# PSUM bank placement of the layer-0 output transposes and the residual read that follows them

A Trainium2 kernel in raw Bass, reviewed for correctness before it was run.

## The reference

~~~python
import numpy as np
import jax
import jax.numpy as jnp
def _softmax(x, axis=-1):
    return jax.nn.softmax(x, axis=axis)
def _gelu(x):
    return jax.nn.gelu(x, approximate=True)
def _silu(x):
    return jax.nn.silu(x)
def _sigmoid(x):
    return jax.nn.sigmoid(x)
def _layernorm(x, axis=-1, eps=1e-05):
    m = jnp.mean(x, axis=axis, keepdims=True)
    v = jnp.var(x, axis=axis, keepdims=True)
    return (x - m) / jnp.sqrt(v + eps)
def _scatter_add(tgt, idx, src, axis=0):
    return tgt.at[idx].add(src)
def _segment_sum(src, seg, n):
    return jax.ops.segment_sum(src, seg, n)
kernel_name = 'mk_adj_preln_d2_adj_r2_f9196b'
def setup_inputs(seed: int=0):
    np.random.seed(seed)
    _w = jnp.asarray
    def _rec_inputs():
        import jax
        import jax.numpy as jnp
        _gk = jax.random.key(seed)
        x = 7.22e-05 + 1 * jax.random.normal(jax.random.fold_in(_gk, 1), (64, 128, 128), jnp.float32)
        _a = jax.random.bernoulli(jax.random.fold_in(_gk, 2), 0.03125, (64, 128, 128))
        _a = jnp.logical_or(_a, jnp.swapaxes(_a, -1, -2))
        _a = jnp.logical_or(_a, jnp.eye(128, dtype=bool))
        _af = _a.astype(jnp.float32)
        adj = _af
        return (x, adj)
    x, adj = _rec_inputs()
    def _L0_gnn_setup():
        import jax, jax.numpy as jnp
        import numpy as np
        from jax import lax
        DIM = 128
        EPS = 1e-05
        def _bn(h, g, b, m, v):
            scale = g / jnp.sqrt(v + EPS)
            return h * scale[None, :, None] + (b - m * scale)[None, :, None]
        def _conv1d(h, w, pad):
            return lax.conv_general_dilated(h, w, window_strides=(1,), padding=[(pad, pad)], dimension_numbers=('NCH', 'OIH', 'NCH'))
        key = jax.random.key(seed)
        ks = jax.random.split(key, 16)
        bs, n, d = (16, 1024, DIM)
        s = 0.05
        return {'x': jax.random.normal(ks[0], (bs, n, d), jnp.float32), 'mask': jnp.ones((bs, n, n), jnp.float32), 'w_se': jax.random.normal(ks[1], (3, d), jnp.float32) * s, 'b_se': jnp.zeros((3,), jnp.float32), 'conv1_w': jax.random.normal(ks[2], (d, d, 1), jnp.float32) * s, 'bn1_g': jnp.ones((d,), jnp.float32), 'bn1_b': jnp.zeros((d,), jnp.float32), 'bn1_m': jnp.zeros((d,), jnp.float32), 'bn1_v': jnp.ones((d,), jnp.float32), 'conv2_w': jax.random.normal(ks[3], (d, d, 17), jnp.float32) * s, 'bn2_g': jnp.ones((d,), jnp.float32), 'bn2_b': jnp.zeros((d,), jnp.float32), 'bn2_m': jnp.zeros((d,), jnp.float32), 'bn2_v': jnp.ones((d,), jnp.float32), 'w_msg': jax.random.normal(ks[4], (d, d), jnp.float32) * s, 'b_msg': jnp.zeros((d,), jnp.float32), 'w_ih': jax.random.normal(ks[5], (3 * d, 2 * d), jnp.float32) * s, 'b_ih': jnp.zeros((3 * d,), jnp.float32), 'w_hh': jax.random.normal(ks[6], (3 * d, d), jnp.float32) * s, 'b_hh': jnp.zeros((3 * d,), jnp.float32)}
    _L0_gnn_all = _L0_gnn_setup()
    _L0_gnn_in = {k: v for k, v in _L0_gnn_all.items() if k in ('w_se', 'b_se', 'conv1_w', 'bn1_g', 'bn1_b', 'bn1_m', 'bn1_v', 'conv2_w', 'bn2_g', 'bn2_b', 'bn2_m', 'bn2_v', 'w_msg', 'b_msg', 'w_ih', 'b_ih', 'w_hh', 'b_hh')}
    del _L0_gnn_all
    def _L1_gnn_setup():
        import jax, jax.numpy as jnp
        import numpy as np
        key = jax.random.key(seed)
        k1, k2, k3, k4 = jax.random.split(key, 4)
        B, N, F_in, F_out = (8, 1024, 128, 128)
        x = jax.random.normal(k1, (B, N, F_in), dtype=jnp.float32)
        adj = jax.random.uniform(k2, (B, N, N), dtype=jnp.float32)
        stdv = 1.0 / np.sqrt(F_out)
        weight = jax.random.uniform(k3, (F_in, F_out), dtype=jnp.float32, minval=-stdv, maxval=stdv)
        bias = jax.random.uniform(k4, (F_out,), dtype=jnp.float32, minval=-stdv, maxval=stdv)
        return {'x': x, 'adj': adj, 'weight': weight, 'bias': bias}
    _L1_gnn_all = _L1_gnn_setup()
    _L1_gnn_in = {k: v for k, v in _L1_gnn_all.items() if k in ('weight', 'bias')}
    del _L1_gnn_all
    return {'x': x, 'adj': adj, 'L0_gnn_w_se': _L0_gnn_in['w_se'], 'L0_gnn_b_se': _L0_gnn_in['b_se'], 'L0_gnn_conv1_w': _L0_gnn_in['conv1_w'], 'L0_gnn_bn1_g': _L0_gnn_in['bn1_g'], 'L0_gnn_bn1_b': _L0_gnn_in['bn1_b'], 'L0_gnn_bn1_m': _L0_gnn_in['bn1_m'], 'L0_gnn_bn1_v': _L0_gnn_in['bn1_v'], 'L0_gnn_conv2_w': _L0_gnn_in['conv2_w'], 'L0_gnn_bn2_g': _L0_gnn_in['bn2_g'], 'L0_gnn_bn2_b': _L0_gnn_in['bn2_b'], 'L0_gnn_bn2_m': _L0_gnn_in['bn2_m'], 'L0_gnn_bn2_v': _L0_gnn_in['bn2_v'], 'L0_gnn_w_msg': _L0_gnn_in['w_msg'], 'L0_gnn_b_msg': _L0_gnn_in['b_msg'], 'L0_gnn_w_ih': _L0_gnn_in['w_ih'], 'L0_gnn_b_ih': _L0_gnn_in['b_ih'], 'L0_gnn_w_hh': _L0_gnn_in['w_hh'], 'L0_gnn_b_hh': _L0_gnn_in['b_hh'], 'L1_gnn_weight': _L1_gnn_in['weight'], 'L1_gnn_bias': _L1_gnn_in['bias']}
def reference(x, adj, L0_gnn_w_se, L0_gnn_b_se, L0_gnn_conv1_w, L0_gnn_bn1_g, L0_gnn_bn1_b, L0_gnn_bn1_m, L0_gnn_bn1_v, L0_gnn_conv2_w, L0_gnn_bn2_g, L0_gnn_bn2_b, L0_gnn_bn2_m, L0_gnn_bn2_v, L0_gnn_w_msg, L0_gnn_b_msg, L0_gnn_w_ih, L0_gnn_b_ih, L0_gnn_w_hh, L0_gnn_b_hh, L1_gnn_weight, L1_gnn_bias):
    import jax
    import jax.numpy as jnp
    def _L0_gnn_ref(x, mask, w_se, b_se, conv1_w, bn1_g, bn1_b, bn1_m, bn1_v, conv2_w, bn2_g, bn2_b, bn2_m, bn2_v, w_msg, b_msg, w_ih, b_ih, w_hh, b_hh):
        import jax, jax.numpy as jnp
        import numpy as np
        from jax import lax
        DIM = 128
        EPS = 1e-05
        def _bn(h, g, b, m, v):
            scale = g / jnp.sqrt(v + EPS)
            return h * scale[None, :, None] + (b - m * scale)[None, :, None]
        def _conv1d(h, w, pad):
            return lax.conv_general_dilated(h, w, window_strides=(1,), padding=[(pad, pad)], dimension_numbers=('NCH', 'OIH', 'NCH'))
        d = x.shape[-1]
        xc = jnp.transpose(x, (0, 2, 1))
        h = _bn(_conv1d(xc, conv1_w, 0), bn1_g, bn1_b, bn1_m, bn1_v)
        h = jax.nn.relu(h)
        h = _bn(_conv1d(h, conv2_w, 8), bn2_g, bn2_b, bn2_m, bn2_v)
        x_conv = jnp.transpose(jax.nn.relu(h + xc), (0, 2, 1))
        s = x @ w_se.T + b_se
        sq = jnp.sum(s * s, axis=-1)
        dist = sq[:, :, None] + sq[:, None, :] - 2.0 * jnp.einsum('bnd,bmd->bnm', s, s)
        A = jnp.exp(-dist) * mask
        msg = jax.nn.relu(x @ w_msg.T + b_msg)
        x_nmp = jnp.einsum('bnm,bmd->bnd', A, msg)
        x_in = jnp.concatenate([x_conv, x_nmp], axis=-1)
        gi = x_in @ w_ih.T + b_ih
        gh = x @ w_hh.T + b_hh
        gi_r, gi_z, gi_n = (gi[..., :d], gi[..., d:2 * d], gi[..., 2 * d:])
        gh_r, gh_z, gh_n = (gh[..., :d], gh[..., d:2 * d], gh[..., 2 * d:])
        r = jax.nn.sigmoid(gi_r + gh_r)
        z = jax.nn.sigmoid(gi_z + gh_z)
        nn_ = jnp.tanh(gi_n + r * gh_n)
        return (1.0 - z) * nn_ + z * x
    def _L1_gnn_ref(x, adj, weight, bias):
        import jax, jax.numpy as jnp
        import numpy as np
        support = jnp.einsum('bni,io->bno', x, weight)
        out = jnp.einsum('bnm,bmo->bno', adj, support)
        return out + bias
    h = jnp.maximum(_layernorm(x, axis=-1), 0.0)
    x = x + _L0_gnn_ref(h, adj, L0_gnn_w_se, L0_gnn_b_se, L0_gnn_conv1_w, L0_gnn_bn1_g, L0_gnn_bn1_b, L0_gnn_bn1_m, L0_gnn_bn1_v, L0_gnn_conv2_w, L0_gnn_bn2_g, L0_gnn_bn2_b, L0_gnn_bn2_m, L0_gnn_bn2_v, L0_gnn_w_msg, L0_gnn_b_msg, L0_gnn_w_ih, L0_gnn_b_ih, L0_gnn_w_hh, L0_gnn_b_hh)
    h = jnp.maximum(_layernorm(x, axis=-1), 0.0)
    x = x + _L1_gnn_ref(h, adj, L1_gnn_weight, L1_gnn_bias)
    return x
_drawn_inputs = setup_inputs
def setup_inputs(seed=0):
    import zlib
    import numpy as np
    out = dict(_drawn_inputs(seed))
    spreads = {'L0_gnn_b_se': (0.0, 0.8),
     'L0_gnn_bn1_g': (1.0, 0.6),
     'L0_gnn_bn1_b': (0.0, 0.404),
     'L0_gnn_bn1_m': (0.0, 0.412),
     'L0_gnn_bn1_v': (1.0, 0.6),
     'L0_gnn_bn2_g': (1.0, 0.6),
     'L0_gnn_bn2_b': (0.0, 0.532),
     'L0_gnn_bn2_m': (0.0, 0.519),
     'L0_gnn_bn2_v': (1.0, 0.6),
     'L0_gnn_b_msg': (0.0, 0.1),
     'L0_gnn_b_ih': (0.0, 0.1),
     'L0_gnn_b_hh': (0.0, 0.323)}
    factors = {'L1_gnn_bias': 2.957}
    for name, (base, spread) in spreads.items():
        noise = np.random.default_rng([zlib.crc32(name.encode()), seed]).standard_normal(out[name].shape)
        drawn = base * np.exp(spread * noise) if base else spread * noise
        out[name] = jnp.asarray(drawn.astype(out[name].dtype))
    for name, factor in factors.items():
        out[name] = (out[name] * factor).astype(out[name].dtype)
    return out
~~~

## The kernel before

This version failed with a data race:

~~~text
PsumBankConflict: PSUM bank conflict (core 0): DVE READ(pH) and the earlier PE WRITE(pH) both use PSUM bank 1, partitions 0-31, and nothing orders them: the earlier instruction is PE instruction #2136 and engine DVE is only synchronized with PE instructions through #2134. Two engines may not access one 2048-byte PSUM bank within the same 32-partition quadrant at the same time, reads included and whether or not their bytes overlap (here partitions 0-127 on PE and 0-127 on DVE): the bank is one single-ported RAM per partition and the hardware does not arbitrate. On trn2 the NEFF runs to completion and NRT reports TRAINIUM_NC_ERROR_TYPE_PSUM_COLLISION (NRT_EXEC_COMPLETED_WITH_ERR, code 1004), a colliding read can return corrupted data and a colliding Activation or DVE write is mostly dropped; measured for every pairing of a PE write, an Activation read or write and a DVE read or write in one block, clean across quadrants and across banks. Order the two with a semaphore wait, or put them on different banks. (neuron-cc's scheduler fences such pairs, in a pass concourse does not run; Tile serializes the accesses to each PSUM bank.)
Prior Instruction I-1148 :  PE Matmult out=[dt.float32@pH_set+384:[[512, 128], [1, 128]]] in=[dt.float32@ident_set:[[128, 128], [1, 128]], dt.float32@oT_set+384:[[512, 128], [1, 128]]] start_tensor_calc=True stop_tensor_calc=True is_transpose=True tile_size=(128, 128) tile_position=(0, 0)  update:S[o_placed]++1
[cut]
~~~

Parts that the change does not touch are left out, as marked.

~~~python
import concourse.bass as bass
from concourse import mybir
from contextlib import ExitStack
F32 = mybir.dt.float32
F32R = mybir.dt.float32r
ALU = mybir.AluOpType
ACT = mybir.ActivationFunctionType
AX = mybir.AxisListType
B, N, D = 64, 128, 128
GG = 4
W = GG * N
NG = B // GG
TAPS = 17
PAD = TAPS // 2
EPS = 1e-5
S = 3
MS = D + S
SR = 4 * (S + 1)
V_G1, V_B1, V_M1, V_V1, V_G2, V_B2, V_M2, V_V2, V_IR, V_IZ, V_IN, V_HR, V_HZ, V_HN = range(14)
V_SB = 14
V_MASK = V_SB + GG * S
NV = V_MASK + GG
HALF = N // 2
TE, TO = (TAPS + 1) // 2, TAPS // 2
HA = HALF + 2
PW = HALF + TE + 2
PE0, PO0 = PAD // 2, PAD // 2 + 1
def gnn_kernel(nc, x_in, adj_in, vec_in, early_in, conv_in, gate_in, late_in, out):
    ctx = ExitStack()
    with ctx:
        def sb(name, shape, dt=F32):
            return ctx.enter_context(nc.sbuf_tensor(name, shape, dt))
        def pb(name):
            return ctx.enter_context(nc.psum_tensor(name, [128, 512], F32))
        def sem(name):
            return ctx.enter_context(nc.semaphore(name))
        x_all = sb("x_all", [128, B * D])
        adj_all = sb("adj_all", [128, B * N])
        vec = sb("vec", [128, NV])
        early = sb("early", [128, 2 * D + S])
        early_hi = sb("early_hi", [128, D], F32R)
        early_lo = sb("early_lo", [128, D], F32R)
        conv = x_all[:, B * D - (TAPS + TO) * D:]
        conv_hi = sb("conv_hi", [128, (TAPS + TO) * D], F32R)
        conv_lo = sb("conv_lo", [128, (TAPS + TO) * D], F32R)
        gate = x_all[:, B * D - (TAPS + TO + 9) * D:B * D - (TAPS + TO) * D]
        gate_hi = sb("gate_hi", [128, 9 * D], F32R)
        gate_lo = sb("gate_lo", [128, 9 * D], F32R)
# ... lines 49 to 102 left out
        zn = sb("zn", [128, W])
        oT = sb("oT", [128, W])
        x1 = sb("x1", [128, W])
        x1b = sb("x1b", [128, W])
        st2 = sb("st2", [128, GG, 6])
# ... lines 108 to 112 left out
        uT = sb("uT", [128, W])
        ident = sb("ident", [128, 128])
        pF = pb("pF")
        pH = pb("pH")
        pAC, pB = pb("pAC"), pb("pB")
        ms_front = pF[:, 0:(GG - 1) * MS].rearrange("p (g v) -> p g v", g=GG - 1)
        ms_last = pB[:, W // 2:W // 2 + MS]
        p_turn = pH[:, 0:N]
        pU = [pH, pF]
        pR, pZ, pI, pN = pb("pR"), pb("pZ"), pb("pI"), pb("pN")
        x_loaded = [sem(f"x_loaded{i}") for i in range(2)]
# ... lines 124 to 173 left out
        def conv_part(n, whose=conv):
            return whose[:, (0, TE * D, TAPS * D)[n]:(TE * D, TAPS * D, (TAPS + TO) * D)[n]]
        def cols(g, c=slice(0, W)):
            return bass.ds(g * W + c.start, c.stop - c.start)
        def graph(g, j):
# ... lines 179 to 183 left out
        def _(sp):
            sp.dma_start(x_all[:, 0:W], x_in[:, 0:W]).then_inc(x_loaded[0], 16)
            sp.dma_start(early[:], early_in).then_inc(early_loaded, 16)
            sp.dma_start(x_all[:, W:2 * W], x_in[:, W:2 * W]).then_inc(x_loaded[1], 16)
            sp.dma_start(conv[:, 0:TAPS * D], conv_in).then_inc(conv_loaded, 16)
            sp.dma_start(gate, gate_in).then_inc(gate_loaded, 16)
            def load(t, u, par):
                loaded(sp, x_loaded, u, par, 2)
                loaded(sp, adj_loaded, u, par, 2)
                sp.dma_start(x_all[:, cols(t + 4)], x_in[:, cols(t + 4)]).then_inc(x_loaded[par], 16)
                sp.dma_start(adj_all[:, cols(t + 4)], adj_in[:, cols(t + 4)]).then_inc(adj_loaded[par], 16)
            def step(t, u, par):
                if live(t, 4) and not (isinstance(t, int) and t + 4 < 2):
                    load(t, u, par)
                if live(t, -1):
                    for c, i in pieces(t, -1):
                        sp.wait_ge(out_set, t + i)
                        sp.dma_start(out[:, cols(t - 1, c)], x_all[:, cols(t - 1, c)]).then_inc(stored, 16)
            for t in range(-2, 2):
                step(t, t // 2, t % 2)
# ... lines 204 to 207 left out
            for t in range(NG - 4, NG + 1):
                step(t, t // 2, t % 2)
            sp.wait_ge(stored, 16 * (NG + 1))
        @block.tensor
        def _(pe):
            def split_product(acc, w_hi, w_lo, m_hi, m_lo, start, stop):
                pe.matmul(acc, w_hi, m_hi, start=start, stop=False)
                pe.matmul(acc, w_hi, m_lo, start=False, stop=False)
                return pe.matmul(acc, w_lo, m_hi, start=False, stop=stop)
            def conv2_taps(par, product, lo, hi):
                taps = TO if product == 1 else TE
                acc = (pAC[:, 0:GG * HA], pB[:, 0:W // 2], pAC[:, 0:W // 2])[product]
                start, width = ((0, HA), (1, HALF), (1, HALF))[product]
                for k in range(lo, hi):
                    w = k if product == 0 or k == TO and product == 2 else (TE + k if product == 1 else TAPS + k)
                    last = split_product(acc, conv_hi[:, w * D:(w + 1) * D], conv_lo[:, w * D:(w + 1) * D],
                                         c1_hi[par][:, product, :, start + k:start + k + width],
                                         c1_lo[par][:, product, :, start + k:start + k + width],
                                         start=k == 0, stop=k == taps - 1)
                return last
            def gate_part(acc, part, which, m_hi, m_lo, start, stop):
                w = slice((3 * part + which) * D, (3 * part + which + 1) * D)
                return split_product(acc[:], gate_hi[:, w], gate_lo[:, w], m_hi[:], m_lo[:], start, stop)
            def step(t, u, par):
                a, g, d = t + 1, t, t - 1
                other = 1 - par
                def conv_a():
                    if t_is(0):
                        pe.wait_ge(conv_split, 1)
                    have(pe, c1lo_set, g + 1)
                    have(pe, ct_set, g)
                    conv2_taps(par, 0, 0, TE).then_inc(convA_done, 1)
                def conv_b():
                    if t_is(0):
                        pe.wait_ge(conv_split, 2)
                    have(pe, msgt_set, g + 1)
                    conv2_taps(par, 1, 0, TO).then_inc(convB_done, 1)
                def conv_c1():
                    if t_is(0):
                        pe.wait_ge(conv_split, 3)
                    have(pe, A2_set, g + 1)
                    conv2_taps(par, 2, 0, 4)
                def conv_c2():
                    conv2_taps(par, 2, 4, TE).then_inc(conv2_done, 1)
                def x_turn(q):
                    if t_is(-1):
                        pe.wait_ge(ident_set, 1)
                    have(pe, hn_set, q + 1)
                    have(pe, nlo_set, q)
                    for j in range(GG):
                        last = pe.transpose(pF[:, j * N:(j + 1) * N], hn[:, j * N:(j + 1) * N], ident[:])
                    last.then_inc(hT_placed, 1)
                def conv1_messages(q, p):
                    if t_is(-1):
                        pe.wait_ge(early_split, 1)
                    have(pe, hlo_set, q + 1)
                    have(pe, out_set, q - 2)
                    split_product(pH[:], early_hi[:], early_lo[:], h_hi[p][:], h_lo[p][:],
                                  True, True).then_inc(conv1_done, 1)
                    have(pe, B2_set, q)
                    for j in range(GG):
                        last = pe.matmul(ms_last if j == GG - 1 else ms_front[:, j, :],
                                         hT[p][:, j * N:(j + 1) * N], w_ms, start=True, stop=True)
                    last.then_inc(msg_done, 1)
                def rows_turn(q):
                    have(pe, pair_set, q + 1)
                    if live(t, -1):
                        have(pe, x1_set, d + 1)
                    else:
                        have(pe, c1_set, q + 1)
                    pe.transpose(p_turn, pair[:].rearrange("p s g x y v -> p (s g x y v)"), ident[:])\
                      .then_inc(turned, 1)
                def distances(q):
                    have(pe, lr_set, q + 1)
                    have(pe, msgt_set, q + 1)
                    pe.matmul(pF[:], left[:], right[:].rearrange("r g n -> r (g n)"), start=True, stop=True)\
                      .then_inc(dist_done, 1)
                def neighbour_sums(q):
                    have(pe, att_set, q + 1)
                    have(pe, msg_set, q + 1)
                    for j in range(GG):
                        last = pe.matmul(pF[:, j * N:(j + 1) * N], msg[:, j * N:(j + 1) * N],
                                         attT[:, j * N:(j + 1) * N], start=True, stop=True)
                    last.then_inc(nmp_done, 1)
                def gates_h():
                    if t_is(0):
                        pe.wait_ge(gate_split, 1)
                    have(pe, v_set, g)
                    have(pe, tz_set, g)
                    gate_part(pN, 2, 2, h_hi[par], h_lo[par], True, True).then_inc(hidden_done, 1)
                    gate_part(pR, 2, 0, h_hi[par], h_lo[par], True, False)
                    gate_part(pZ, 2, 1, h_hi[par], h_lo[par], True, False)
                def gates_n():
                    have(pe, nlo_set, g + 1)
                    gate_part(pR, 1, 0, n_hi[par], n_lo[par], False, False)
                    gate_part(pZ, 1, 1, n_hi[par], n_lo[par], False, False)
                    gate_part(pI, 1, 2, n_hi[par], n_lo[par], True, False)
                def gates_c():
                    have(pe, xclo_set, g + 1)
                    gate_part(pR, 0, 0, xc_hi, xc_lo, False, True).then_inc(gates_done, 1)
                    gate_part(pZ, 0, 1, xc_hi, xc_lo, False, True).then_inc(gates_done, 1)
                    gate_part(pI, 0, 2, xc_hi, xc_lo, False, True).then_inc(gates_done, 1)
                def o_turn():
                    if live(t, 1):
                        have(pe, c1_set, a + 1)
                    else:
                        have(pe, out_set, d)
                    for c, i in pieces(t, -1):
                        have(pe, oT_set, d + 1 + i)
                        for j in graphs(c):
                            last = pe.transpose(pH[:, j * N:(j + 1) * N], oT[:, j * N:(j + 1) * N], ident[:])
                        last.then_inc(o_placed, 1)
                def adj_h2():
                    for c, i in pieces(t, -1):
                        have(pe, h2_set, d + 1 + i)
                        for j in graphs(c):
                            last = pe.matmul(pU[i][:, j * N:(j + 1) * N], h2[:, j * N:(j + 1) * N],
                                             adj_all[:, graph(d, j)], start=True, stop=True)
                        last.then_inc(uT_done, 1)
                def layer2():
                    if t_is(1):
                        pe.wait_ge(late_loaded, 16)
                    for c, i in pieces(t, -1):
                        have(pe, uT_set, d + 1 + i)
                        for j in graphs(c):
                            last = pe.matmul(pU[i][:, j * N:(j + 1) * N], uT[:, j * N:(j + 1) * N], w_l1,
                                             start=True, stop=True)
                        last.then_inc(l1_done, 1)
                def t_is(n):
                    return isinstance(t, int) and t == n
                front, middle, back = live(t, 1), live(t), live(t, -1)
                if t_is(-1):
                    x_turn(a)
                    conv1_messages(a, other)
                    rows_turn(a)
                    return
                if t_is(0):
                    conv_a()
                    distances(g)
                    conv_b()
                    neighbour_sums(g)
                    conv_c1()
                    x_turn(a)
                    conv_c2()
                    conv1_messages(a, other)
                    gates_h()
                    rows_turn(a)
                    gates_n()
                    distances(a)
                    gates_c()
                    neighbour_sums(a)
                    return
                if middle:
                    conv_a()
                if front:
                    x_turn(a)
                if middle:
                    conv_b()
                if front:
                    conv1_messages(a, other)
                if middle:
                    conv_c1()
                if back:
                    o_turn()
                if middle:
                    conv_c2()
                if front:
                    rows_turn(a)
                if middle:
                    gates_h()
                if front:
                    distances(a)
                if middle:
                    gates_n()
                if middle:
                    gates_c()
                if back:
                    adj_h2()
                if front:
                    neighbour_sums(a)
                if back:
                    layer2()
            steps(pe, step)
        @block.scalar
        def _(act):
            act.dma_start(vec[:], vec_in).then_inc(vec_loaded, 16)
            act.dma_start(adj_all[:, 0:W], adj_in[:, 0:W]).then_inc(adj_loaded[0], 16)
            act.dma_start(adj_all[:, W:2 * W], adj_in[:, W:2 * W]).then_inc(adj_loaded[1], 16)
            act.dma_start(late[:], late_in).then_inc(late_loaded, 16)
            act.wait_ge(half_set, 1)
            act.activation(warm[:], neg_half[:, 0:1], ACT.Tanh)
            def step(t, u, par):
                a, g, d = t + 1, t, t - 1
                other = 1 - par
                if live(t):
                    have(act, convA_done, g + 1)
                    have(act, base_set, g)
                    act.activation(A2[:].rearrange("p g m -> p (g m)"), pAC[:, 0:GG * HA], ACT.Identity, bias=0.0,
                                   scale=bn_a[:, 1:2]).then_inc(A2_set, 1)
                if live(t, 1):
                    have(act, hT_placed, a + 1)
                    have(act, zh_set, a - 1)
                    act.activation(hT[other][:], pF[:], ACT.Relu).then_inc(hT_set, 1)
                if live(t):
                    have(act, convB_done, g + 1)
                    have(act, even_set, g)
                    act.activation(B2[:].rearrange("p g m -> p (g m)"), pB[:, 0:W // 2], ACT.Identity, bias=0.0,
                                   scale=bn_a[:, 1:2]).then_inc(B2_set, 1)
                if live(t, 1):
                    if isinstance(t, int) and t == -1:
                        act.wait_ge(conv_loaded, 16)
                        act.activation(conv_part(0, conv_hi), conv_part(0), ACT.Copy).then_inc(conv_rounded, 1)
                        act.wait_ge(pads_set, 1)
                        act.wait_ge(vecs_set, 1)
                    have(act, conv1_done, a + 1)
                    have(act, c1lo_set, a)
                    nodes = pH[:].rearrange("p (g m two) -> p g m two", g=GG, two=2)
                    act.activation(c1[:, 0, :, PE0:PE0 + HALF], nodes[:, :, :, 0], ACT.Relu, bias=bn_b[:, 0:1],
                                   scale=bn_a[:, 0:1])
                    act.activation(c1[:, 1, :, PO0:PO0 + HALF], nodes[:, :, :, 1], ACT.Relu, bias=bn_b[:, 0:1],
                                   scale=bn_a[:, 0:1]).then_inc(c1_set, 1)
# ... lines 429 to 456 left out
                if live(t, -1):
                    have(act, l1_done, d)
                    for c, i in pieces(t, -1):
                        have(act, uT_done, d + 1 + i)
                        act.activation(uT[:, c], pU[i][:, c], ACT.Copy).then_inc(uT_set, 1)
                if live(t, 1):
                    have(act, nmp_done, a + 1)
# ... lines 464 to 471 left out
        def _(dve):
# ... lines 473 to 475 left out
                                  ALU.subtract).then_inc(conv_split, 1)
            def normalise1(t, u, par):
                b = t + 2
                loaded(dve, x_loaded, u, par, 2)
                for j in range(GG):
                    last = dve.bn_stats(st1[:, j, :], x_all[:, graph(b, j)])
                last.then_inc(st1_set, 1)
                have(dve, st1_set, b + 1)
                carry(dve)
                for j in range(GG):
                    last = dve.bn_aggr(mv1[:, j, :], st1[:, j, :])
                last.then_inc(mv1_set, 1)
                have(dve, mv1_set, b + 1)
                dve.tensor_scalar(ve1[:], mv1[:, :, 1], EPS, None, ALU.add).then_inc(ve1_set, 1)
            def apply1(t):
                b = t + 2
                have(dve, rs1_set, b + 1)
                have(dve, hT_placed, b)
                for j in range(GG):
                    last = dve.tensor_scalar(hn[:, j * N:(j + 1) * N], x_all[:, graph(b, j)], mv1[:, j, 0:1],
                                             rs1[:, j:j + 1], ALU.subtract, ALU.mult)
                last.then_inc(hn_set, 1)
            def statistics2(c, n):
                have(dve, x1_set, n)
                for j in graphs(c):
                    last = dve.bn_stats(st2[:, j, :], x1[:, j * N:(j + 1) * N])
                last.then_inc(st2_set, 1)
                have(dve, st2_set, n)
                carry(dve)
                for j in graphs(c):
                    last = dve.bn_aggr(mv2[:, j, :], st2[:, j, :])
                last.then_inc(mv2_set, 1)
                have(dve, mv2_set, n)
                j = slice(c.start // N, c.stop // N)
                dve.tensor_scalar(ve2[:, j], mv2[:, j, 1], EPS, None, ALU.add).then_inc(ve2_set, 1)
            dve.memset(neg_half[:], -0.5).then_inc(half_set, 1)
            normalise1(-2, -1, 0)
            dve.wait_ge(vec_loaded, 16)
            dve.tensor_scalar(bn_var[:, 0:1], vec[:, V_V1:V_V1 + 1], EPS, None, ALU.add)
            dve.tensor_scalar(bn_var[:, 1:2], vec[:, V_V2:V_V2 + 1], EPS, None, ALU.add).then_inc(var_set, 1)
            dve.tensor_tensor(rz_s[:], vec[:, V_IR:V_IZ + 1], vec[:, V_HR:V_HZ + 1], ALU.add).then_inc(rzs_set, 1)
            dve.wait_ge(early_loaded, 16)
            dve.tensor_copy(early_hi[:], early[:, 0:D]).then_inc(early_rounded, 1)
            dve.wait_ge(early_rounded, 1)
            dve.tensor_tensor(early_lo[:], early[:, 0:D], early_hi[:].bitcast(F32), ALU.subtract)\
               .then_inc(early_split, 1)
            apply1(-2)
            dve.wait_ge(bnrs_set, 1)
            dve.tensor_tensor(bn_a[:, 0:1], bn_rs[:, 0:1], vec[:, V_G1:V_G1 + 1], ALU.mult)
            dve.tensor_tensor(bn_a[:, 1:2], bn_rs[:, 1:2], vec[:, V_G2:V_G2 + 1], ALU.mult).then_inc(bna_set, 1)
            dve.wait_ge(bna_set, 1)
            dve.tensor_tensor(bn_t[:, 0:1], bn_a[:, 0:1], vec[:, V_M1:V_M1 + 1], ALU.mult)
            dve.tensor_tensor(bn_t[:, 1:2], bn_a[:, 1:2], vec[:, V_M2:V_M2 + 1], ALU.mult).then_inc(bnt_set, 1)
            dve.wait_ge(bnt_set, 1)
            dve.tensor_tensor(bn_b[:, 0:1], vec[:, V_B1:V_B1 + 1], bn_t[:, 0:1], ALU.subtract)
            dve.tensor_tensor(bn_b[:, 1:2], vec[:, V_B2:V_B2 + 1], bn_t[:, 1:2], ALU.subtract)
            dve.wait_ge(rzs_set, 1)
            dve.tensor_scalar(rz_b[:], rz_s[:], 0.5, None, ALU.mult)
            dve.tensor_scalar(hn_b[:], vec[:, V_HN:V_HN + 1], 0.5, None, ALU.mult).then_inc(vecs_set, 1)
            def step(t, u, par):
                a, g, d = t + 1, t, t - 1
                other = 1 - par
                if live(t, 1):
                    have(dve, hT_set, a + 1)
                    dve.tensor_copy(h_hi[other][:], hT[other][:]).then_inc(hhi_set, 1)
                    have(dve, hhi_set, a + 1)
                    dve.tensor_tensor(h_lo[other][:], hT[other][:], h_hi[other][:].bitcast(F32), ALU.subtract)\
                       .then_inc(hlo_set, 1)
                if isinstance(t, int) and t == -1:
                    conv_low(0)
                if live(t, 2):
                    normalise1(t, u, par)
                if live(t, 1):
                    if isinstance(t, int) and t == -1:
                        dve.wait_ge(ones_set, 1)
                    bias = vec[:, V_SB:V_SB + GG * S].rearrange("p (g v) -> p g v", g=GG)
                    halves = svx[:].bitcast(F32)
                    rows = pair[:].rearrange("p s g x y v -> p s (g x) y v")
                    have(dve, msg_done, a + 1)
                    dve.tensor_tensor(sv[:, 0:GG - 1, 0:S], ms_front[:, :, D:MS], bias[:, 0:GG - 1, :], ALU.add)
                    dve.tensor_tensor(sv[:, GG - 1, 0:S], ms_last[:, D:MS], bias[:, GG - 1, :], ALU.add)\
                       .then_inc(s_set, 1)
                    have(dve, s_set, a + 1)
                    dve.tensor_tensor(sq[:], sv[:, :, 0:S], sv[:, :, 0:S], ALU.mult).then_inc(sq_set, 1)
                    have(dve, sq_set, a + 1)
                    dve.tensor_reduce(sv[:, :, S], sq[:], AX.X, ALU.add).then_inc(sv_set, 1)
                    have(dve, sv_set, a + 1)
                    dve.tensor_copy(svx[:, :, 0, :], sv[:]).then_inc(svhi_set, 1)
                    have(dve, svhi_set, a + 1)
                    dve.tensor_tensor(svx[:, :, 1, :], sv[:], halves[:, :, 0, :], ALU.subtract).then_inc(svlo_set, 1)
                    have(dve, svlo_set, a + 1)
                    have(dve, turned, a)
                    of_x = halves.rearrange("p g x v -> p (g x) v")
                    dve.tensor_copy(rows[:, 0, :, 0, 0:S], of_x[:, :, 0:S])
                    dve.tensor_copy(rows[:, 0, :, 1, 0:S], of_x[:, :, 0:S])
                    for x in range(2):
                        dve.tensor_scalar(pair[:, 1, :, x, :, 0:S], halves[:, :, :, 0:S], -2.0, None, ALU.mult)
                    dve.tensor_copy(rows[:, 0, :, 0, S], of_x[:, :, S])
                    dve.tensor_copy(rows[:, 1, :, 1, S], of_x[:, :, S]).then_inc(pair_set, 1)
                if live(t, 1):
                    if isinstance(t, int) and t == -1:
                        dve.wait_ge(late_loaded, 16)
                    have(dve, msg_set, a)
                    dve.tensor_tensor(msg_t[:, 0:GG - 1, :], ms_front[:, :, 0:D], msg_bias[:, 0:GG - 1, :], ALU.add)
                    dve.tensor_tensor(msg_t[:, GG - 1, :], ms_last[:, 0:D], msg_bias[:, GG - 1, :], ALU.add)\
                       .then_inc(msgt_set, 1)
                if live(t, -1):
                    have(dve, x1b_set, d)
                    for c, i in pieces(t, -1):
                        have(dve, o_placed, d + 1 + i)
                        dve.scalar_tensor_tensor(x1[:, c], pH[:, c], 0.5, x_all[:, cols(d, c)], ALU.mult, ALU.add)\
                           .then_inc(x1_set, 1)
                        statistics2(c, d + 1 + i)
                if live(t, 1):
                    have(dve, turned, a + 1)
                    have(dve, dist_done, a)
                    dve.tensor_copy(left[:], p_turn[0:GG * SR, :])
                    dve.tensor_tensor(right[:], p_turn[GG * SR:2 * GG * SR, :].unsqueeze(1)
                                      .to_broadcast([GG * SR, GG, N]),
                                      vec[GG * SR:2 * GG * SR, V_MASK:V_MASK + GG].unsqueeze(2)
                                      .to_broadcast([GG * SR, GG, N]), ALU.mult).then_inc(lr_set, 1)
                if isinstance(t, int) and t == -1:
                    conv_low(1)
                    dve.tensor_tensor(conv_part(2), conv[:, 0:TO * D], conv[:, TE * D:TAPS * D],
                                      ALU.add).then_inc(sum_set, 1)
                    conv_low(2)
                if live(t):
                    phase = ct[:].rearrange("p (g m two) -> p g m two", g=GG, two=2)
                    have(dve, conv2_done, g + 1)
                    have(dve, even_set, g + 1)
                    dve.scalar_tensor_tensor(phase[:, :, :, 1], pAC[:, 0:W // 2].rearrange("p (g m) -> p g m", g=GG),
                                             bn_a[:, 1:2], base_ob[:], ALU.mult, ALU.add).then_inc(ct_set, 1)
                    have(dve, ct_set, g + 1)
                    have(dve, gates_done, 3 * g)
                    dve.tensor_scalar(xc_hi[:], ct[:], 0.0, None, ALU.max).then_inc(xchi_set, 1)
                    have(dve, xchi_set, g + 1)
                    dve.scalar_tensor_tensor(xc_lo[:], ct[:], 0.0, xc_hi[:].bitcast(F32), ALU.max, ALU.subtract)\
                       .then_inc(xclo_set, 1)
                if live(t, -1):
                    have(dve, h2_set, d)
                    for c, i in pieces(t, -1):
                        have(dve, rs2_set, d + 1 + i)
                        for j in graphs(c):
                            last = dve.tensor_scalar(hn2[:, j * N:(j + 1) * N], x1[:, j * N:(j + 1) * N],
                                                     mv2[:, j, 0:1], rs2[:, j:j + 1], ALU.subtract, ALU.mult)
                        last.then_inc(hn2_set, 1)
                if live(t, 1):
                    loaded(dve, adj_loaded, u, par, 1)
                    have(dve, exp_set, a + 1)
                    have(dve, nmp_done, a)
                    dve.tensor_tensor(attT[:], expd[:], adj_all[:, cols(a)], ALU.mult).then_inc(att_set, 1)
                if live(t, 2):
                    apply1(t)
                if isinstance(t, int) and t == -1:
                    dve.wait_ge(gate_rounded, 1)
                    dve.tensor_tensor(gate_lo[:], gate, gate_hi[:].bitcast(F32), ALU.subtract).then_inc(gate_split, 1)
                if live(t):
                    have(dve, ghn_set, g + 1)
                    have(dve, tr_set, g + 1)
                    dve.scalar_tensor_tensor(rh[:], tr[:], 1.0, ghn[:], ALU.add, ALU.mult).then_inc(u_set, 1)
                    have(dve, u_set, g + 1)
                    have(dve, gates_done, 3 * g + 3)
                    for c, i in pieces(t):
                        dve.tensor_tensor(v[:, c], pI[:, c], rh[:, c], ALU.add).then_inc(v_set, 1)
                    have(dve, tz_set, g + 1)
                    dve.scalar_tensor_tensor(zh[:], tz[:], 1.0, hT[par][:], ALU.add, ALU.mult).then_inc(zh_set, 1)
                if live(t, 1):
                    have(dve, nhi_set, a + 1)
                    dve.tensor_tensor(n_lo[other][:], pF[:], n_hi[other][:].bitcast(F32), ALU.subtract)\
                       .then_inc(nlo_set, 1)
                if live(t):
                    have(dve, o_placed, g)
                    for c, i in pieces(t):
                        have(dve, nn_set, g + 1 + i)
                        dve.scalar_tensor_tensor(zn[:, c], tz[:, c], 1.0, nn[:, c], ALU.subtract, ALU.mult)\
                           .then_inc(zn_set, 1)
                        have(dve, zn_set, g + 1 + i)
                        dve.tensor_tensor(oT[:, c], zh[:, c], zn[:, c], ALU.subtract).then_inc(oT_set, 1)
                if live(t, -1):
                    have(dve, x1b_set, d + 1)
                    for c, i in pieces(t, -1):
                        have(dve, l1_done, d + 1 + i)
                        dve.tensor_tensor(x_all[:, cols(d, c)], pU[i][:, c], x1b[:, c], ALU.add)\
                           .then_inc(out_set, 1)
            steps(dve, step)
        @block.gpsimd
        def _(pool):
            pool.memset(ident[:], 0.0).then_inc(ident_zero, 1)
            pool.wait_ge(ident_zero, 1)
            pool.affine_select(out=ident[:], in_=ident[:], compare_op=ALU.not_equal, fill=1.0, base=0,
                               pattern=[[-1, 128]], channel_multiplier=1).then_inc(ident_set, 1)
            pool.memset(c1[:], 0.0).then_inc(pads_set, 1)
            pool.memset(pair[:, 0, :, :, 1, S:S + 1], 1.0)
            pool.memset(pair[:, 1, :, :, 0, S:S + 1], 1.0).then_inc(ones_set, 1)
            pool.wait_ge(half_set, 1)
            pool.wait_ge(ve1_set, 1)
            pool.tensor_tensor(rs1[:], ve1[:], neg_half[:], ALU.pow).then_inc(rs1_set, 1)
            pool.wait_ge(var_set, 1)
            pool.tensor_tensor(bn_rs[:], bn_var[:], neg_half[:, 0:2], ALU.pow).then_inc(bnrs_set, 1)
            pool.wait_ge(vecs_set, 1)
            def step(t, u, par):
                a, g, d = t + 1, t, t - 1
                other = 1 - par
                if live(t):
                    have(pool, A2_set, g + 1)
                    have(pool, ct_set, g)
                    phase = hTb[par][:].rearrange("p (g m two) -> p g m two", g=GG, two=2)
                    pool.tensor_tensor(base_e[:], phase[:, :, :, 0], A2[:, :, 0:HALF], ALU.add)
                    pool.tensor_tensor(base_o[:], phase[:, :, :, 1], A2[:, :, 1:HALF + 1], ALU.subtract)\
                        .then_inc(base_set, 1)
                    have(pool, base_set, g + 1)
                    have(pool, B2_set, g + 1)
                    have(pool, xclo_set, g)
                    evens = ct[:].rearrange("p (g m two) -> p g m two", g=GG, two=2)[:, :, :, 0]
                    pool.tensor_tensor(evens, base_e[:], B2[:], ALU.add)
                    pool.tensor_tensor(base_ob[:], base_o[:], B2[:], ALU.subtract).then_inc(even_set, 1)
                if live(t, 2):
                    have(pool, ve1_set, t + 3)
                    have(pool, hn_set, t + 2)
                    pool.tensor_tensor(rs1[:], ve1[:], neg_half[:], ALU.pow).then_inc(rs1_set, 1)
                if live(t, 1):
                    have(pool, hT_set, a + 1)
                    carry(pool)
                    pool.tensor_scalar(hTb[other][:], hT[other][:], bn_b[:, 1:2], 1.0, ALU.add, ALU.mult)\
                        .then_inc(hTb_set, 1)
                    have(pool, c1_set, a + 1)
                    pool.tensor_tensor(c1[:, 2, :, PE0:PO0 + HALF], c1[:, 0, :, PE0:PO0 + HALF],
                                       c1[:, 1, :, PE0:PO0 + HALF], ALU.add).then_inc(c1sum_set, 1)
                    have(pool, conv2_done, a - 1)
                    have(pool, c1sum_set, a + 1)
                    carry(pool)
                    pool.tensor_scalar(c1_hi[other][:], c1[:], 1.0, 0.0, ALU.mult, ALU.add).then_inc(c1hi_set, 1)
                    have(pool, c1hi_set, a + 1)
                    pool.tensor_tensor(c1_lo[other][:], c1[:], c1_hi[other][:].bitcast(F32), ALU.subtract)\
                        .then_inc(c1lo_set, 1)
                if live(t, -1):
# ... lines 712 to 717 left out
                    have(pool, out_set, d)
                    pool.tensor_tensor(x1b[:], x1[:], l1_bias, ALU.add).then_inc(x1b_set, 1)
            steps(pool, step)
def kernel(**inputs):
# ... lines 722 to 729 left out
    vec = np.concatenate([vec, np.broadcast_to(np.tile(f["b_se"], GG), (128, GG * S)), mask], axis=1)
    rows = lambda b: np.broadcast_to(np.tile(b, GG), (128, W))
# ... lines 732 to 743 left out
    args = [nc.dram_tensor(k, a.shape, F32, kind="ExternalInput").ap() for k, a in arrays.items()]
    out = nc.dram_tensor("out", (N, B * D), F32, kind="ExternalOutput").ap()
# ... lines 746 to 749 left out
~~~

## The change

The last group is drained in two column pieces so that turning back, normalising, the adjacency product and storing can overlap. The change gives each piece's output transpose its own PSUM bank through `pU = [pH, pF]`, as `adj_h2` and `layer2` already do. The Vector engine then forms the first piece's residual from `pH` while the Tensor engine fills `pF` with the second. Trips with a single piece still use `pH`.

~~~diff
--- before.py
+++ after.py
@@ -314,9 +314,9 @@
                         have(pe, out_set, d)
                     for c, i in pieces(t, -1):
                         have(pe, oT_set, d + 1 + i)
                         for j in graphs(c):
-                            last = pe.transpose(pH[:, j * N:(j + 1) * N], oT[:, j * N:(j + 1) * N], ident[:])
+                            last = pe.transpose(pU[i][:, j * N:(j + 1) * N], oT[:, j * N:(j + 1) * N], ident[:])
                         last.then_inc(o_placed, 1)
                 def adj_h2():
                     for c, i in pieces(t, -1):
                         have(pe, h2_set, d + 1 + i)
@@ -582,9 +582,9 @@
                 if live(t, -1):
                     have(dve, x1b_set, d)
                     for c, i in pieces(t, -1):
                         have(dve, o_placed, d + 1 + i)
-                        dve.scalar_tensor_tensor(x1[:, c], pH[:, c], 0.5, x_all[:, cols(d, c)], ALU.mult, ALU.add)\
+                        dve.scalar_tensor_tensor(x1[:, c], pU[i][:, c], 0.5, x_all[:, cols(d, c)], ALU.mult, ALU.add)\
                            .then_inc(x1_set, 1)
                         statistics2(c, d + 1 + i)
                 if live(t, 1):
                     have(dve, turned, a + 1)
~~~

## The check

The check is the build for the chip, then a run in the instruction-level simulator with its race detector on. The run must end, and the outputs must be finite and agree with the reference within bounds. The ways it can end:

A. it passes
B. a data race: two accesses to the same memory (SBUF, PSUM or DRAM) that nothing orders, a PSUM bank conflict among them
C. a semaphore race: a wait that different increments can meet, or an increment or clear that is not ordered with a wait and can change what the wait sees
D. deadlock or hang: instructions wait on each other for ever, whether the build finds the cycle, the simulator stops, or the run times out
E. NaN or inf turns up in an output or on the way
F. wrong values: finite, but they differ from the reference by more than the check allows
G. a read of memory that was never written or still holds another tile's data, or an access out of bounds
H. the build refuses the kernel: no space, an operand or instruction that the hardware rules do not allow, or a check of the builder such as low-precision accumulation
I. the chip stops the program with an error

## The review, before the run

**Where the old fault sat.** One full round of PE work is 78 conv2 matmuls, 27 gate matmuls, 4 `x_turn`, 3 + 4 in `conv1_messages`, 1 `rows_turn`, 1 `distances`, 4 `neighbour_sums`, and 4 each in `o_turn`, `adj_h2` and `layer2`. That is 134, and 16 groups give 2144. Instruction #2136 has eight after it, exactly the last `adj_h2` and `layer2`. It is therefore `j = 3` of `o_turn` at t = 16, and #2134 is `j = 1`. The split is two halves of two graphs, and group 15 is where it bites. `sp.wait_ge(stored, 16 * (NG + 1))` agrees: 15 whole stores plus two halves make 17.

**pF when piece 1 is transposed (t = 16).** This is the new use and the first suspicion.
- The last PE write to `pF` is `neighbour_sums(15)` at t = 14. ACT reads it for `n_hi`, and DVE reads it for `n_lo` after `have(dve, nhi_set, a + 1)`.
- At t = 15 `gates_n` executes `have(pe, nlo_set, g + 1)`, so `nlo_set >= 16`. That covers the DVE read and, through it, the ACT read.
- `x_turn` relies on the same chain every round with `have(pe, nlo_set, q)`.
- No front work runs at t = 15 or 16. At t = 15 `adj_h2` and `layer2` have one piece and stay in `pH`.

**pH when piece 0 is transposed.** `have(pe, out_set, d)` asks for 15, so group 14's layer-2 result has been read. Piece 1 no longer enters this bank, so the reported pair is gone. PSUM collisions go by bank and 32-partition quadrant, whatever the columns (the Trainium skill, "PSUM — Partial Sum Buffer"), so separate banks are a sufficient cure.

**DVE reads.** `have(dve, o_placed, d + 1 + i)` asks for 16 before reading `pH[:, 0:256]` and 17 before `pF[:, 256:512]`. Writer and reader both index `pU[i]` with the same `c`, and two 128-column transposes fill each range. No unwritten column is read.

**Reuse by adj_h2.** Piece i waits `h2_set >= 16 + i`. The chain is the `x1` read, statistics, `hn2`, `h2`, then PE. DVE waits on its own `x1_set` inside `statistics2`. Piece 0 overwrites `pH` and piece 1 overwrites `pF`, each after its own read. The old version could also have had `adj_h2` piece 0 in `pH` against the piece-1 residual read. That pair is gone as well.

**Rest of the drain.**
- ACT copies `uT` from `pU[i]` after `uT_done >= 16 + i`.
- `layer2` writes `pU[i]` after `uT_set >= 16 + i`.
- The final DVE add waits `l1_done >= 16 + i`.
- While PE writes `pH` for piece 0, ACT may read `pF` for piece 1. Those are different banks.
- SP waits for `out_set` 16 and 17 and stores disjoint columns.

**Earlier trips.** The store count leaves one piece for groups 0 to 14, so i = 0 and the code is the same as before. The dynamic loop is unaffected.

**Semaphores and deadlock.** No wait or increment changes. `oT_set`, `o_placed`, `x1_set`, `uT_done`, `l1_done` and `out_set` each end at 17 and have one incrementing engine. At t = 16 the order is transposes, residuals, statistics, `h2`, adjacency, `uT`, layer 2, output. No stage waits on a later one.

**WAR in SBUF.** `x1` is protected from GpSimd's `x1b` read by `x1b_set >= 15`, `uT` by `l1_done >= 15`, and `x1b` by `out_set >= 15`.

**Numerics and legality.** Both banks are fp32 `[128, 512]`. `oT = zh - zn` is twice the layer output, and the 0.5 restores it. Each transpose overwrites, and the later matmuls use `start=True`, so stale accumulation bits do not matter. The residual instruction still has one PSUM input.

**Least trust.** The omitted GpSimd lines that produce `rs2` per piece, and the omitted ACT lines that produce `h2`. Writing all of `rs2` for piece 1 could race with the piece-0 `hn2` read. The per-piece waits on `rs2_set` and the sliced `ve2[:, j]` suggest column slices.

Chances: A 88%, B 5%, C 1%, D 1%, E 0.5%, F 3%, G 0.5%, H 0.5%, I 0.5%.

Forecast: A

## The result

The version passed the check.

## Why

**What the two runs decide.** The versions differ in two lines, and both now index `pU[i]`. The earlier run failed on "DVE READ(pH) and the earlier PE WRITE(pH)", and the later run passed under the same check. That pair is therefore cured, and nothing the failure might have hidden showed up after it.

**Which accesses collided.** The prior instruction reads `oT_set+384`, so it is `j = 3`. DVE was synchronised through #2134, two instructions before #2136, which makes that `j = 1`. DVE had waited for the first piece and was reading `pH` while PE transposed the second piece into the same bank. By the review's count of 134 PE instructions per group, this is t = 16, group 15. The waits on `d + 1 + i` also keep their counts only if the last group alone is split.

**Why two banks suffice.** With `pU = [pH, pF]`, piece 0 is transposed into `pH` and piece 1 into `pF`. DVE waits `have(dve, o_placed, d + 1 + i)`, which is 16 and then 17, before reading the matching bank. While PE transposes piece 1 into `pF`, `pH` is the only PSUM bank that DVE reads.

**Why pF is free at that moment.** This is the riskiest place, because `o_turn` has no wait of its own for `pF`; `have(pe, out_set, d)` is about `pH`. The last PE writer of `pF` is `neighbour_sums(15)` at t = 14. DVE reads it as `n_lo`, after `nhi_set`. At t = 15 PE passes `have(pe, nlo_set, g + 1)` in `gates_n`, with g + 1 = 16. No `x_turn`, `conv1_messages`, `distances` or `neighbour_sums` runs at t = 15 or 16, since they belong to the front group.

**Why adj_h2 may reuse both banks.** DVE issues `hn2` only after the loop that forms both pieces of `x1`. `statistics2` waits `have(dve, x1_set, n)` for each piece. By the time `h2` of piece 0 can exist, both residual reads are complete, provided the omitted `h2` code waits on `hn2_set`.

**Small slips that would break it (not run).**
- Changing only the PE line would leave DVE reading `pH[:, 256:512]`, which still holds group 14's layer-2 result. The values would be finite and wrong, with no race between the pieces.
- Changing only the DVE line would keep the reported collision, and piece 1 would read group 15's neighbour sums.
- Writing `pU = [pF, pH]` would send every single-piece `o_turn` to `pF`. On the trips that also have front work (t = 1 to 14), `ms_front` has just been filled there by `conv1_messages`, and `o_turn` waits for none of its readers.

**What is not settled.** The bodies of `pieces`, `have` and `live`, the `rs2` code and the `h2` code are left out, so the chain through them rests on the pass. The numerical margin is not shown.

## On a chip

The Trainium skill, "PSUM — Partial Sum Buffer", reports that two engines on different PSUM banks ran clean on trn2, so the cured pair should hold there too. Nothing shown compares the simulator's float32r products or its `pow` and `Tanh` results with silicon, so the accuracy on a chip is open, as is the run time.

## The review in hindsight

The forecast of A was right. The deciding step was closing the new use of `pF` with `gates_n`'s `have(pe, nlo_set, g + 1)` at t = 15, together with the absence of front work in the last two trips. Placing the old fault by counting PE instructions also agreed with `oT_set+384` in the message.

One side claim is wrong: "The old version could also have had `adj_h2` piece 0 in `pH` against the piece-1 residual read." In DVE's code the `hn2` loop stands after the loop that reads both pieces, and `statistics2` waits on `x1_set` for piece 1 before it goes on. The `h2` of piece 0 follows from that `hn2`, so this pair was already ordered if the omitted `h2` code waits on `hn2_set`. The review traced the chain piece by piece and did not use DVE's program order across the two loops. The forecast did not depend on it.

The review also did not mention that `ms_front` lies in `pF`. It is harmless at t = 16, because messages belong to the front group.

## What to carry to other kernels

When work is split into pieces so that a producer and a consumer on two engines overlap, give each piece its own PSUM bank; disjoint columns of one bank are not enough on trn2. Then find, on each other engine, the last access to the bank newly borrowed, and the wait that orders the new writer after it; that wait may stand in an earlier trip and under another stage's name. Check too that the bank's next writer waits for the new reader. Change the writer and the reader together, and check that the unsplit trips still use the old bank.
